# A change to a kernel

A Trainium2 kernel in raw Bass. Each change is traced through the code before it is run; then its result is given, and at the end why.

## The inputs

From the reference program:

~~~python
kernel_name = 'mk_metaformer_d1_conv_nhwc256_r4_212c16'
~~~

The reference program's inputs, by name, type and shape:

~~~text
x: float32 [8, 16, 16, 64]
L0_conv_w_in: float32 [64, 64]
L0_conv_b_in: float32 [64]
L0_conv_dw_kernel: float32 [3, 3, 1, 64]
L0_conv_dw_bias: float32 [64]
L0_conv_ln_gamma: float32 [64]
L0_conv_ln_beta: float32 [64]
L0_conv_w_off: float32 [64, 144]
L0_conv_b_off: float32 [144]
L0_conv_w_mask: float32 [64, 72]
L0_conv_b_mask: float32 [72]
L0_conv_w_out: float32 [64, 64]
L0_conv_b_out: float32 [64]
L0_ffn_Wr: float32 [64, 8]
L0_ffn_br: float32 [8]
L0_ffn_ln_g: float32 [8, 64]
L0_ffn_ln_b: float32 [8, 64]
L0_ffn_W1: float32 [8, 64, 256]
L0_ffn_b1: float32 [8, 256]
L0_ffn_W2: float32 [8, 256, 64]
L0_ffn_b2: float32 [8, 64]
~~~

## The kernel

This version passes the check below. Parts that the changes do not touch are left out, as marked.

~~~python
from contextlib import ExitStack
import concourse.bass as bass
from concourse import mybir
F32 = mybir.dt.float32
F16 = mybir.dt.float16
ALU = mybir.AluOpType
ACT = mybir.ActivationFunctionType
AX = mybir.AxisListType
P = 128
B, H, W, C = 8, 16, 16, 64
G, K2 = 8, 9
GC = C // G
Q = G // 2
S = G * K2
TILES = B * H * W // P
TP = 4
CHUNKS = TILES // TP
NT = TP * P
HW = H * W
CELLS, LOC = 4, 5
KC = H * CELLS
NV = GC * 2 * LOC
NP = Q * K2
PB = 6
FILLS = NP * TP // PB
FQ = FILLS // Q
QC = C // 2
E, HID = 8, 256
HC = HID // P
HR = 4
# ... lines 31 to 33 left out
Z_SCALE = 2.0 ** 8
W1_SCALE = 2.0 ** 6
TAP_SCALE = 2.0 ** 6
NR = 97
F_WH, F_WL, F_SQ, F_Y0, F_FR, F_CELL, F_LOW = range(7)
FW = K2 * 2
# ... lines 40 to 59 stand in the diff
def tables_done(a, r):
    return r if a == 0 else 2 + (NP + 2) * (a - 1) + PE_AT["table"][r] + 1 + r
def fills_done(n):
    return -(-n * TP // PB)
CI = {}
_at = 0
for _name, _n in (("ident", P), ("ubase", S), ("vbase", 2 * S), ("pix", H), ("loc", LOC), ("thr", CELLS - 1),
# ... lines 67 to 70 left out
def build(nc, x, affine, taps, biases, vectors, W1, b1, W2, b2, table, out):
    x_d = x.rearrange("b h w c -> (b h w) c").rearrange("(t p) c -> p t c", p=P)
    out_d = out.rearrange("b h w c -> (b h w) c").rearrange("(t p) c -> p t c", p=P)
    with ExitStack() as ctx:
        def sb(name, shape, dtype=F32):
            return ctx.enter_context(nc.sbuf_tensor(name, shape, dtype))
        def bank(name, banks=1):
            return ctx.enter_context(nc.psum_tensor(name, [P, banks * 512], F32))
        def sem(name):
            return ctx.enter_context(nc.semaphore(name))
# ... lines 81 to 87 left out
        dw_high = sb("dw_high", [P, K2, C], F16)
        dw_low = sb("dw_low", [P, K2, C], F16)
        dw_f = sb("dw_f", [C, K2, C])
        rows_in = sb("rows_in", [K2 + 2, C])
        cols = sb("cols", [C, K2 + 2])
# ... lines 93 to 99 left out
        own_row = sb("own_row", [P, 2, 3, QC], F16)
        row_below = sb("row_below", [P, 2, QC], F16)
# ... lines 102 to 109 left out
        w1_high = sb("w1_high", [P, E * HID], F16)
        w1_low = sb("w1_low", [NR, E * HID], F16)
        w2_s = sb("w2_s", [P, E * HC, C])
# ... lines 113 to 115 left out
        before = const[:, CI["before"][0]:CI["before"][1]]
# ... lines 117 to 121 left out
        sel_hi = sb("sel_hi", [P, FW, KC], F16)
        sel_lo = sb("sel_lo", [P, FW, KC], F16)
# ... lines 124 to 126 left out
        sel_row = sb("sel_row", [P, KC])
        sel_cell = sb("sel_cell", [P, KC])
        sel_sq = sb("sel_sq", [P, KC])
        sel_csq = sb("sel_csq", [P, KC])
        sel_u = sb("sel_u", [P, KC])
        coef_hi = sb("coef_hi", [P, KC])
        coef_lo = sb("coef_lo", [P, KC])
# ... lines 134 to 146 left out
        x1_t = sb("x1_t", [C + 1, NT])
        v = sb("v", [P, B, 3, Q, GC, 2, LOC], F16)
        px = sb("px", [P, TP * S])
        py = sb("py", [P, TP * S])
# ... lines 151 to 163 left out
        mx = sb("mx", [P, TP, Q, 2])
# ... lines 165 to 167 left out
        esum = sb("esum", [P, TP * Q, 2])
        esn = sb("esn", [P, TP * Q, 2])
        rsum = sb("rsum", [P, TP * Q, 2])
        feat = sb("feat", [P, TP, Q, P], F16)
        dl = sb("dl", [P, TP * S, LOC])
        wx = [sb(f"wx{r}", [P, NP, TP, 2 * LOC]) for r in range(2)]
# ... lines 174 to 180 stand in the diff
        out_s = x_tok
        y_st = sb("y_st", [P, TP, 6])
        y_mv = sb("y_mv", [P, TP, 2])
        y_ve = sb("y_ve", [P, 2, TP])
        y_r = sb("y_r", [P, 2, TP])
        y_s = sb("y_s", [P, TP])
# ... lines 187 to 202 left out
        h_all = sb("h_all", [P, HR, HC, 2 * P])
        h_t = [h_all[:, r, :, :] for r in range(HR)]
        w1_raw = h_all[0:C, :, :, :].rearrange("p r a n -> p (r a n)")
        bias_1 = h_all[C:C + 1, :, :, :].rearrange("p r a n -> p (r a n)")
# ... lines 207 to 212 left out
        m_lo = [bank(f"m_ps{r}") for r in range(2)]
        m_hi = bank("m_ps2", 2)
        m_ps = [m_lo[0][:], m_lo[1][:], m_hi[:, 0:512], m_hi[:, 512:1024]]
        s_x = sem("s_x")
        s_x_rest = sem("s_x_rest")
        s_tab = sem("s_tab")
# ... lines 219 to 224 stand in the diff
        s_dwd = sem("s_dwd")
        s_lnb_ps = sem("s_lnb_ps")
        s_bias = sem("s_bias")
        s_w1s = sem("s_w1s")
        s_w1h = sem("s_w1h")
        s_w1 = sem("s_w1")
        s_znl = sem("s_znl")
        s_chain = sem("s_chain")
        s_xn = sem("s_xn")
# ... lines 234 to 248 left out
        s_va = sem("s_va")
        s_vd = sem("s_vd")
# ... lines 251 to 256 left out
        s_feat = sem("s_feat")
# ... lines 258 to 267 left out
        s_ga_rd = sem("s_ga_rd")
        s_tree = sem("s_tree")
        s_tap = sem("s_tap")
        s_samp = sem("s_samp")
# ... lines 272 to 287 left out
        s_ht = sem("s_ht")
        s_y_mm = sem("s_y_mm")
# ... lines 290 to 297 left out
        def _(sp):
            sp.dma_start(x_tok[:, 0:TP, :], x_d[:, 0:TP, :]).then_inc(s_x, 16)
            sp.dma_start(const[:], table).then_inc(s_tab, 16)
            sp.dma_start(aff[:], affine).then_inc(s_wa, 16)
            sp.dma_start(rows_in[0:K2, :], taps.rearrange("o (k c) -> (o k) c", k=K2)).then_inc(s_wa, 16)
            sp.dma_start(rows_in[K2:K2 + 2, :], biases.rearrange("o (n c) -> (o n) c", n=2)).then_inc(s_wa, 16)
# ... lines 304 to 308 left out
            sp.dma_start(bias_1, b1).then_inc(s_wd, 16)
            sp.dma_start(w2_s[:].rearrange("p a c -> p (a c)"), W2).then_inc(s_wd, 16)
            sp.dma_start(b2_in[:], b2.rearrange("o (m r) -> (o m) r", r=2 * C)).then_inc(s_wd, 16)
# ... lines 312 to 316 left out
        def _(pool):
            steps = [0]
            def then(ins):
                steps[0] += 1
                ins.then_inc(s_tree, 1)
                pool.wait_ge(s_tree, steps[0])
            def input_rstd(a):
                pool.wait_ge(s_x_ve, a + 1)
                pool.tensor_tensor(x_rstd[:], x_ve[:], mhalf, ALU.pow).then_inc(s_x_rstd, 1)
            def conv_rstd(a):
                pool.wait_ge(s_c_ve, a + 1)
                pool.tensor_tensor(c_rstd[:], c_ve[:], mhalf, ALU.pow).then_inc(s_c_rstd, 1)
            def inner_rstd(d):
# ... lines 330 to 343 stand in the diff
                then(pool.tensor_tensor(yb[:, :, 0:2, :], yb[:, :, 0:2, :], yb[:, :, 2:4, :], ALU.add))
                then(pool.tensor_tensor(yb[:, :, 0, :], yb[:, :, 0, :], yb[:, :, 1, :], ALU.add))
                pool.tensor_tensor(out_s[:, d * TP + 2 * i:d * TP + 2 * i + 2, :], yb[:, :, 0, :], x2[:, 2 * i:2 * i + 2, :],
                                   ALU.add).then_inc(s_out, 1)
            pool.memset(xpad[:], 0.0)
            pool.memset(dw_low[:], 0.0)
            pool.memset(w_in_low[:], 0.0)
            pool.memset(bias[:], 0.0)
            pool.memset(ones[:], 1.0)
            pool.memset(xq_left[:], 0.0)
# ... lines 354 to 375 stand in the diff
                        conv_rstd(j + 1)
                    if has_d and n == POOL_AT["inner_rstd"]:
                        inner_rstd(j - 1)
                    if j + 2 < CHUNKS and n == POOL_AT["input_rstd"]:
                        input_rstd(j + 2)
# ... lines 381 to 387 stand in the diff
            chain = [0]
            def mark(ins):
                chain[0] += 1
                ins.then_inc(s_chain, 1)
                return chain[0]
            def link(ins):
                dve.wait_ge(s_chain, mark(ins))
            def selections():
# ... lines 396 to 401 left out
                dve.tensor_reduce(sel_in[:], by_f, axis=AX.X, op=ALU.add)
                link(dve.tensor_reduce(sel_own[:], by_f.rearrange("p f s -> p s f"), axis=AX.X, op=ALU.add))
# ... lines 404 to 419 left out
                for sel, coef in ((sel_hi, coef_hi), (sel_lo, coef_lo)):
                    ins = dve.tensor_tensor(sel[:], sel_own[:].unsqueeze(2).to_broadcast([P, FW, KC]),
                                            coef[:].unsqueeze(1).to_broadcast([P, FW, KC]), ALU.mult)
# ... lines 423 to 435 left out
            def input_stats(a):
                moments(x_st, x_mv, x_tok[:, a * TP:(a + 1) * TP, :])
                dve.tensor_scalar(x_ve[:], x_mv[:, :, 1], 1e-6, None, ALU.add).then_inc(s_x_ve, 1)
            def input_norm(a):
# ... lines 440 to 442 left out
                normalise(xn, x_tok[:, a * TP:(a + 1) * TP, :], x_mv, x_rstd, s_xn)
            def input_low(a):
# ... lines 445 to 449 left out
            def conv_stats(a):
# ... lines 451 to 453 left out
            def conv_norm(a):
                dve.wait_ge(s_c_rstd, a + 1)
                normalise(x1n, m_ps[2][:, 0:TP * C].rearrange("p (t c) -> p t c", c=C), c_mv, c_rstd, s_x1n)
            def project_low(a):
# ... lines 458 to 461 left out
                        image_bias[:], xq[0:C, i, 0:H, :], ALU.add, ALU.subtract)
                link(ins)
                dve.tensor_copy(xq_left[:, :, 0:H, 1:CELLS], xq[:, :, 0:H, CELLS - 1:W - 1:CELLS]).then_inc(s_xql, 1)
            def image_out(a):
                dve.wait_ge(s_vps, 2 * a + 2)
# ... lines 467 to 473 stand in the diff
            row = lambda f: feat[:].rearrange("p t q r -> p (t q) r")[:, :, f * FW:(f + 1) * FW]
            def positions(a):
                om = m_hi[:].rearrange("p (t n) -> p t n", t=TP)
                off = om[:, :, 0:2 * S].rearrange("p t (q g k o) -> p t q k g o", q=Q, g=2, k=K2)
                logit = om[:, :, 2 * S:3 * S].rearrange("p t (q g k) -> p t q g k", q=Q, g=2)
                dve.wait_ge(s_om, a + 1)
                for t in range(TP):
                    dve.tensor_tensor(by_tap(py)[:, t, :, :, :], off[:, t, :, :, :, 1],
                                      vbase[:, t % 2, :].rearrange("p (q k g) -> p q k g", q=Q, k=K2), ALU.add)
                for t in range(TP):
                    ins = dve.tensor_tensor(by_tap(px)[:, t, :, :, :], off[:, t, :, :, :, 0],
                                            ubase.rearrange("p (q k g) -> p q k g", q=Q, k=K2), ALU.add)
                n_pos = mark(ins)
                n_mx = mark(dve.tensor_reduce(mx[:], logit, axis=AX.X, op=ALU.max))
# ... lines 488 to 490 left out
                for t in range(TP):
                    ins = dve.tensor_tensor(by_tap(es)[:, t, :, :, :], logit[:, t, :, :, :].rearrange("p q g k -> p q k g"),
                                            mx[:, t, :, :].unsqueeze(2).to_broadcast([P, Q, K2, 2]), ALU.subtract)
# ... lines 494 to 500 left out
            def rows(a):
# ... lines 502 to 504 left out
                dve.wait_ge(s_zero, 2)
# ... lines 506 to 525 left out
                dve.tensor_tensor(row(F_WL), by_q(wf), row(F_WH), ALU.subtract).then_inc(s_feat, 1)
            def columns(a):
                n_a = mark(dve.tensor_scalar(edge_a[:], py[:], 1.0, 0.0, ALU.add, ALU.max))
                n_b = mark(dve.tensor_scalar(edge_b[:], py[:], -1.0, float(H), ALU.mult, ALU.add))
                dve.tensor_tensor(dl[:], uloc[:].unsqueeze(2).to_broadcast([P, TP * S, LOC]),
                                  loc.to_broadcast([P, TP * S, LOC]), ALU.subtract).then_inc(s_dl, 1)
                dve.wait_ge(s_chain, n_b)
                link(dve.scalar_tensor_tensor(edge[:], edge_b[:], 0.0, edge_a[:], ALU.max, ALU.min))
            def tap_weights(a):
                dve.wait_ge(s_ex, a + 1)
                exv = ex[:].rearrange("p (t q k g) -> p (t q) k g", t=TP, q=Q, k=K2)
                link(dve.tensor_reduce(esum[:], exv.rearrange("p q k g -> p q g k"), axis=AX.X, op=ALU.add))
                link(dve.reciprocal(rsum[:], esum[:]))
                link(dve.scalar_tensor_tensor(mask[:], edge[:], 1.0, ex[:], ALU.min, ALU.mult))
                link(dve.tensor_tensor(mask[:].rearrange("p (n k g) -> p n k g", k=K2, g=2),
                                       mask[:].rearrange("p (n k g) -> p n k g", k=K2, g=2),
                                       rsum[:].unsqueeze(2).to_broadcast([P, TP * Q, K2, 2]), ALU.mult))
                dve.wait_ge(s_hx, a + 1)
                if a > 1:
                    dve.wait_ge(s_ga_rd, FILLS * (a - 1))
                dve.tensor_tensor(wx[a % 2][:].rearrange("p n t (g l) -> p t n g l", g=2),
                                  dl[:].rearrange("p (t n g) l -> p t n g l", t=TP, g=2),
                                  mask[:].rearrange("p (t n g) -> p t n g", t=TP, g=2).unsqueeze(4)
                                  .to_broadcast([P, TP, NP, 2, LOC]), ALU.mult).then_inc(s_wx, 1)
            def weigh(j, m):
# ... lines 551 to 557 stand in the diff
                    ga_ps[m % 2][:, 0:PB * NV].rearrange("p (n c l) -> p n c l", n=PB, c=GC),
                    wx[j % 2][:].rearrange("p n t l -> p (n t) l")[:, m * PB:(m + 1) * PB, :]
# ... lines 560 to 571 stand in the diff
                dve.wait_ge(s_lnb_ps, q + 1)
                dve.tensor_tensor(bias_1[:, n], m_ps[1][C:C + 1, :], bias_1[:, n], ALU.add).then_inc(s_bias, 1)
            def keep_b2():
                dve.wait_ge(s_b2p, 1)
                dve.tensor_copy(b2_col[:], m_ps[0][:, 0:E // 2]).then_inc(s_b2, 1)
            def scale_w1():
                dve.wait_ge(s_lnb_ps, HR)
# ... lines 579 to 582 left out
            def low_w1():
                dve.wait_ge(s_w1h, 3)
                dve.wait_ge(s_bias, HR)
                dve.tensor_tensor(w1_low[0:C, :], w1_raw, w1_high[0:C, :], ALU.subtract)
                dve.scalar_tensor_tensor(w1_low[NR - 1:NR, :], bias_1, W1_SCALE, w1_low[C:C + 1, :],
                                         ALU.mult, ALU.subtract).then_inc(s_w1, 1)
            def residual(d):
# ... lines 590 to 597 left out
            def inner_norm(d):
# ... lines 599 to 603 left out
            def zn_low(d):
# ... lines 605 to 607 left out
            def route(d):
# ... lines 609 to 613 left out
                link(dve.tensor_reduce(lmax[:], lg[:], axis=AX.X, op=ALU.max))
# ... lines 615 to 624 left out
                dve.tensor_reduce(rank[:], cmp_gt[:], axis=AX.X, op=ALU.add)
                link(dve.tensor_reduce(rank_eq[:], cmp_eq[:], axis=AX.X, op=ALU.add))
                link(dve.tensor_tensor(rank[:], rank[:], rank_eq[:], ALU.add))
                link(dve.tensor_scalar(top[:], rank[:], 2.0, None, ALU.is_lt))
            def expert_weights(d):
                dve.wait_ge(s_lx, d + 1)
                link(dve.tensor_tensor(ptop[:], lx[:], top[:], ALU.mult))
                link(dve.tensor_reduce(psm[:], ptop[:], axis=AX.X, op=ALU.add))
                link(dve.reciprocal(prs[:], psm[:]))
                link(dve.tensor_tensor(wexp[:], ptop[:], prs[:].unsqueeze(2).to_broadcast([P, TP, E]), ALU.mult))
            def outputs_in(d, i):
# ... lines 636 to 642 left out
            def combine_last(i):
                d = CHUNKS - 1
                dve.wait_ge(s_y_rd, 2 * d + i + 1)
                link(dve.tensor_reduce(ysum[:], yb[:].rearrange("p t e c -> p t c e"), axis=AX.X, op=ALU.add))
                dve.tensor_tensor(out_s[:, d * TP + 2 * i:d * TP + 2 * i + 2, :], ysum[:], x2[:, 2 * i:2 * i + 2, :],
                                  ALU.add).then_inc(s_out, 1)
            def body(j, has_a, has_d):
                dve.wait_ge(s_wx, j + 1)
                for n in range(NP):
                    if has_d:
                        if n == DVE_AT["lane_sum"][Q - 1]:
                            lane_sum(j - 1, Q - 1)
                        if n == DVE_AT["residual"]:
                            residual(j - 1)
                        if n == DVE_AT["inner_norm"]:
                            inner_norm(j - 1)
                        if n == DVE_AT["zn_low"]:
                            zn_low(j - 1)
                        if n == DVE_AT["route"]:
                            route(j - 1)
                        if n == DVE_AT["expert_weights"]:
                            expert_weights(j - 1)
                        for i in range(2):
                            if n == DVE_AT["outputs_in"][i]:
                                outputs_in(j - 1, i)
                    if j + 2 < CHUNKS:
                        if n == DVE_AT["input_stats"]:
                            input_stats(j + 2)
                        if n == DVE_AT["input_norm"]:
                            input_norm(j + 2)
                    if has_a:
                        if n == DVE_AT["input_low"]:
                            input_low(j + 1)
                        if n == DVE_AT["conv_stats"]:
                            conv_stats(j + 1)
                        if n == DVE_AT["project_low"]:
                            project_low(j + 1)
                        if n == DVE_AT["conv_norm"]:
                            conv_norm(j + 1)
                        if n == DVE_AT["image_out"]:
                            image_out(j + 1)
                        if n == DVE_AT["positions"]:
                            positions(j + 1)
                        if n == DVE_AT["rows"]:
                            rows(j + 1)
                        if n == DVE_AT["columns"]:
                            columns(j + 1)
                        if n == DVE_AT["tap_weights"]:
                            tap_weights(j + 1)
                    for q in range(Q - 1):
                        if n == DVE_AT["lane_sum"][q]:
                            lane_sum(j, q)
                    if j == 0:
                        for q in range(HR):
                            if n == DVE_AT["bias_1"][q]:
                                add_bias_1(q)
                        if n == DVE_AT["b2"]:
                            keep_b2()
                        if n == DVE_AT["w1_scale"]:
                            scale_w1()
                        if n == DVE_AT["w1_low"]:
                            low_w1()
# ... lines 705 to 710 stand in the diff
            dve.tensor_copy(ident_h[:], ident).then_inc(s_ident, 1)
            by_half = ident[:, 0:P].rearrange("p (v q g c) -> p v g q c", v=2, q=Q, g=2)
            below = row_below[:].rearrange("p g (q c) -> p g q c", q=Q)
            own = own_row[:].rearrange("p g v (q c) -> p g v q c", q=Q)
            for g in range(2):
                for kind in range(2):
# ... lines 717 to 720 left out
            input_norm(0)
            dve.wait_ge(s_cols, 1)
            link(dve.tensor_copy(cols[:], m_ps[1][0:C, 0:K2 + 2]))
            link(dve.scalar_tensor_tensor(dw_f[:], ident[0:C, 0:C].unsqueeze(1).to_broadcast([C, K2, C]), TAP_SCALE,
                                          cols[:, 0:K2].unsqueeze(2).to_broadcast([C, K2, C]), ALU.mult, ALU.mult))
            dve.tensor_scalar(image_bias[:], cols[:, K2 + 1:K2 + 2], V_SCALE, None, ALU.mult)
            dve.tensor_copy(dw_high[C:P, :, :], dw_f[:])
            link(dve.tensor_copy(dw_high[0:C, :, :], dw_f[:]))
            dve.wait_ge(s_zero, 1)
            dve.tensor_tensor(dw_low[0:C, :, :], dw_f[:], dw_high[0:C, :, :], ALU.subtract)
            link(dve.tensor_scalar(bias[0:1, :], bias_raw[:], TAP_SCALE, None, ALU.mult))
            dve.scalar_tensor_tensor(bias[32:33, :], bias_raw[:], TAP_SCALE, bias[0:1, :], ALU.mult, ALU.subtract)
            dve.wait_ge(s_win, 1)
            dve.scalar_tensor_tensor(w_in_low[0:C, :], w_in_s, V_SCALE, w_in_high[0:C, :], ALU.mult, ALU.subtract).then_inc(s_dwd, 1)
            input_low(0)
            selections()
# ... lines 737 to 743 stand in the diff
            columns(0)
            tap_weights(0)
            for half in range(2):
                dve.tensor_scalar(w_r_high[half * C:(half + 1) * C, :], w_r[0:C, :], W1_SCALE, None, ALU.mult).then_inc(s_wr, 1)
            dve.wait_ge(s_wr, 2)
# ... lines 749 to 751 left out
            input_stats(1)
            input_norm(1)
            for j in range(CHUNKS):
                body(j, j + 1 < CHUNKS, j > 0)
            lane_sum(CHUNKS - 1, Q - 1)
            residual(CHUNKS - 1)
            inner_norm(CHUNKS - 1)
            zn_low(CHUNKS - 1)
            route(CHUNKS - 1)
            expert_weights(CHUNKS - 1)
            for i in range(2):
                outputs_in(CHUNKS - 1, i)
                combine_last(i)
        @block.scalar
        def _(act):
            def pad_image(a):
# ... lines 768 to 772 left out
            def project_high(a):
# ... lines 774 to 781 left out
            def image_out(a):
                act.wait_ge(s_vps, 2 * a + 1)
                for g in range(2):
                    ins = act.copy(
                        v[g * KC:(g + 1) * KC, 2 * a, :, :, :, :, :].rearrange("p v q c g l -> p (v q c) g l")[:, :, g, :],
                        m_ps[3][g * KC:(g + 1) * KC, 0:LOC * 3 * QC].rearrange("p (l n) -> p n l", l=LOC))
                ins.then_inc(s_va, 1)
            def conv_gelu(a):
                act.wait_ge(s_x1nT, a + 1)
                act.activation(x1_t[0:C, :], m_ps[3][0:C, :], ACT.Gelu, bias=bet, scale=gam).then_inc(s_x1t, 1)
            def tap_exp(a):
                act.wait_ge(s_es, a + 1)
                act.activation(ex[:], es[:], ACT.Exp).then_inc(s_ex, 1)
            def hat_x(a):
# ... lines 796 to 812 left out
            def samples_out(d):
                act.wait_ge(s_sT, d + 1)
                act.copy(samp_t[0:C, :], m_ps[1][0:C, :]).then_inc(s_st, 1)
            def zn_out(d):
# ... lines 817 to 819 left out
            def router_exp(d):
                act.wait_ge(s_le, d + 1)
                act.activation(lx[:], le[:], ACT.Exp).then_inc(s_lx, 1)
            def hidden(d, n):
                act.wait_ge(s_h, d * (2 * E) + n + 1)
                if n >= HR or d > 0:
                    act.wait_ge(s_y_mm, d * (2 * E) + n - HR + 1)
                act.activation(h_t[n % HR].rearrange("p a n -> p (a n)"), m_ps[n % 2], ACT.Gelu,
                               scale=1.0 / (W1_SCALE * Z_SCALE)).then_inc(s_ht, 1)
            def high_w1(n):
                if n < 2:
                    act.wait_ge(s_w1s, 1)
# ... lines 832 to 837 stand in the diff
                if i == 1 or d > 0:
                    act.wait_ge(s_yt, 2 * d + i)
                if i == 0 and d == 0:
                    act.wait_ge(s_b2, 1)
                for m in range(E // 2):
# ... lines 843 to 845 left out
            def body(j, has_a, has_d):
                for n in range(NP):
                    weights_out(j, n)
                    if has_a:
                        for r in range(2):
                            if n == PE_AT["table"][r]:
                                table_out(j + 1, r)
                    if has_d:
                        if n == ACT_AT["samples_out"]:
                            samples_out(j - 1)
                        if n == ACT_AT["zn_out"]:
                            zn_out(j - 1)
                    if has_a:
                        if n == ACT_AT["pad_image"]:
                            pad_image(j + 1)
                        if n == ACT_AT["project_high"]:
                            project_high(j + 1)
                        if n == ACT_AT["image_out"]:
                            image_out(j + 1)
                        if n == ACT_AT["conv_gelu"]:
                            conv_gelu(j + 1)
                        if n == ACT_AT["tap_exp"]:
                            tap_exp(j + 1)
                    if has_d and n == ACT_AT["router_exp"]:
                        router_exp(j - 1)
                    if has_a and n == ACT_AT["hat_x"]:
                        hat_x(j + 1)
                    if has_d:
                        for u in range(2 * E):
                            if n == ACT_AT["hidden"][u]:
                                hidden(j - 1, u)
                        for i in range(2):
                            if n == ACT_AT["outputs_out"][i]:
                                outputs_out(j - 1, i)
                    if j == 0:
                        for i in range(3):
                            if n == ACT_AT["w1_high"][i]:
                                high_w1(i)
            act.wait_ge(s_wa, N_WA)
            for half in range(2):
                ins = act.activation(w_in_high[half * C:(half + 1) * C, :], w_in_s, ACT.Copy, scale=V_SCALE)
            ins.then_inc(s_win, 1)
            act.wait_ge(s_zero, 1)
# ... lines 889 to 895 stand in the diff
            for r in range(2):
                table_out(0, r)
            hat_x(0)
            for j in range(CHUNKS):
                body(j, j + 1 < CHUNKS, j > 0)
            samples_out(CHUNKS - 1)
            zn_out(CHUNKS - 1)
            router_exp(CHUNKS - 1)
            for n in range(2 * E):
                if n == E:
                    outputs_out(CHUNKS - 1, 0)
                hidden(CHUNKS - 1, n)
            outputs_out(CHUNKS - 1, 1)
        @block.tensor
        def _(pe):
# ... lines 911 to 919 left out
            def input_t(a):
                pe.wait_ge(s_xn, a + 1)
                transposes(xn, m_ps[0]).then_inc(s_xnT, 1)
            def convolve(a, t):
                pe.wait_ge(s_xpad, a + 1)
                to = m_ps[2][:, t * C:(t + 1) * C]
                y0 = (t % 2) * (H // 2)
                for k in range(K2):
                    at = xpad[:, k % 3, t // 2, y0 + k // 3:y0 + k // 3 + H // 2, :].rearrange("c y x -> c (y x)")
                    pe.matmul(to, at, dw_high[:, k, :], start=(k == 0), stop=False)
                    pe.matmul(to, at, dw_low[:, k, :], start=False, stop=False)
                ins = pe.matmul(to, ones[:], bias[:], start=False, stop=True)
                if t == TP - 1:
                    ins.then_inc(s_conv, 1)
            def project(a):
                image = xpad[:, 1, :, 1:H + 1, :]
                pe.matmul(m_ps[3][0:C, :], w_in_high[:], image, start=True, stop=False)
# ... lines 937 to 953 stand in the diff
                for t in range(TP):
                    ins = pe.matmul(m_ps[2 + t // 2][:, 256 * (t % 2):256 * (t % 2) + 3 * S],
                                    x1_t[:, t * P:(t + 1) * P], w_om, start=True, stop=True)
                ins.then_inc(s_om, 1)
            def features_t(a, r):
                pe.wait_ge(s_feat, a + 1)
# ... lines 960 to 970 left out
            def weights_t(j, n):
                q, k = n // K2, n % K2
# ... lines 973 to 978 left out
            def gather(j, n):
                pe.wait_ge(s_wkl, units_done(j, n) + 1)
                pe.wait_ge(s_wkh, units_done(j, n) + 1)
                for t in range(TP):
                    slot = n * TP + t
                    m, at = slot // PB, slot % PB
                    if at == 0 and FILLS * j + m >= 2:
                        pe.wait_ge(s_ga_rd, FILLS * j + m - 1)
                    high, low, step = (v[:, 2 * j + t // 2, i, n // K2, :, :, :].rearrange("p c g l -> p (c g l)")
                                       for i in range(3))
                    w_h, w_l = (wk[n % WR][:, i, t * P:(t + 1) * P] for i in range(2))
                    to = ga_ps[m % 2][:, at * NV:(at + 1) * NV]
                    pe.matmul(to, w_h, high, start=True, stop=False)
                    pe.matmul(to, w_h, low, start=False, stop=False)
                    ins = pe.matmul(to, w_l, step, start=False, stop=True)
                    if at == PB - 1:
                        ins.then_inc(s_ga, 1)
            def samples_t(d):
                pe.wait_ge(s_samp, Q * (d + 1))
                transposes(samp[:].rearrange("p t g c -> p t (g c)"), m_ps[1]).then_inc(s_sT, 1)
            def project_out(d):
# ... lines 1000 to 1004 left out
            def router(d):
                pe.wait_ge(s_znl, d + 1)
                if d == 0:
                    pe.wait_ge(s_wr, 3)
                for t in range(TP):
                    to = m_ps[1][:, t * E:(t + 1) * E]
# ... lines 1011 to 1018 stand in the diff
                if q == 0:
                    pe.wait_ge(s_wd, N_WD)
                else:
                    pe.wait_ge(s_bias, q)
                for i in range(2):
                    e = 2 * q + i
                    ins = pe.matmul(m_ps[1][0:C + 1, i * HID:(i + 1) * HID], lnb_col[:, e, :],
# ... lines 1026 to 1032 stand in the diff
                    pe.wait_ge(s_znl, d + 1)
                if n == 1:
                    pe.wait_ge(s_lg_rd, d + 1)
                if n >= 2:
                    pe.wait_ge(s_ht, d * (2 * E) + n - 1)
                i, e = n // E, n % E
                for a in range(HC):
                    c0 = e * HID + a * P
                    pe.matmul(m_ps[n % 2][:, a * 2 * P:(a + 1) * 2 * P], w1_high[:, c0:c0 + P],
                              zn_both[:, i * 2 * P:(i + 1) * 2 * P], start=True, stop=False)
# ... lines 1043 to 1060 stand in the diff
                    for e in range(E // 2):
                        ins = pe.transpose(m_ps[2 + t][:, e * P:(e + 1) * P], y_sb[:, e, t * P:(t + 1) * P], ident)
                ins.then_inc(s_yt, 1)
            def body(j, has_a, has_d):
                for n in range(NP):
                    weights_t(j, n)
                    if n > 0:
                        gather(j, n - 1)
                    elif j > 0:
                        gather(j - 1, NP - 1)
                    if has_d:
                        if n == PE_AT["samples_t"]:
                            samples_t(j - 1)
# ... lines 1074 to 1080 stand in the diff
                        if n == PE_AT["b2"]:
                            columns_b2()
                        for q in range(HR):
                            if n == PE_AT["bias_1"][q]:
                                bias_product(q)
                    if has_a:
                        if n == PE_AT["input_t"]:
                            input_t(j + 1)
                        for t in range(TP):
                            if n == PE_AT["convolve"][t]:
                                convolve(j + 1, t)
                        if n == PE_AT["project"]:
                            project(j + 1)
                        for i in range(2):
                            if n == PE_AT["image_t"][i]:
                                image_t(j + 1, i)
                        if n == PE_AT["conv_t"]:
                            conv_t(j + 1)
                        if n == PE_AT["offsets"]:
                            offsets(j + 1)
                        for r in range(2):
                            if n == PE_AT["table"][r]:
                                features_t(j + 1, r)
                    if has_d:
# ... lines 1105 to 1112 stand in the diff
            pe.transpose(m_ps[1][0:C, 0:K2 + 2], rows_in[:], ident[0:K2 + 2, 0:K2 + 2]).then_inc(s_cols, 1)
            input_t(0)
            pe.wait_ge(s_dwd, 1)
            pe.wait_ge(s_xpad, 1)
            project(0)
            for t in range(TP):
                convolve(0, t)
            pe.wait_ge(s_ident, 2)
            image_t(0, 0)
            image_t(0, 1)
            conv_t(0)
            pe.wait_ge(s_zero, 2)
            offsets(0)
            for r in range(2):
                features_t(0, r)
            pe.wait_ge(s_sel, 1)
# ... lines 1129 to 1146 stand in the diff
    f = lambda n: np.ascontiguousarray(inputs[n])
    c = lambda n: f("L0_conv_" + n)
    m = lambda n: f("L0_ffn_" + n)
    with_bias = lambda w, b: np.concatenate([w, b[None, :]], 0)
    lnb = np.zeros((C, E, C + 1), np.float32)
    lnb[:, :, C] = m("ln_b").T
    return {
# ... lines 1154 to 1157 left out
        "taps": c("dw_kernel").reshape(1, K2 * C),
# ... lines 1159 to 1162 left out
        "W2": m("W2").reshape(E * HC, P, C).transpose(1, 0, 2).reshape(P, E * HC * C),
        "b2": m("b2").reshape(1, E * C),
        "table": shape_table(),
    }
def shape_table():
# ... lines 1168 to 1171 left out
    k = np.arange(K2)
    tap = lambda a: np.broadcast_to(a[:, None, :, None], (P, Q, K2, 2)).reshape(P, S)
# ... lines 1174 to 1177 left out
    put("loc", np.arange(LOC) - 1)
# ... lines 1179 to 1197 left out
~~~

## The check

Each version is built for the chip and then run in the instruction-level simulator with its race detector on. The run must end, and the outputs must be finite and agree with the reference within bounds. A version can fail by a data race, a semaphore race, a deadlock, NaN or inf, wrong values, a read of memory that it has not written, or a refusal by the build. The simulator fills memory that was never written with NaN and refuses most reads of bytes that still belong to an earlier tile. The race detector takes semaphore waits and drains, with what follows from them, as order. Queue order serves between TensorE's matmuls and transposes, except in the row-tile case below; on another engine it does not order a compute instruction's write after an earlier compute instruction's read, whatever the distance. It also counts as data races, when nothing orders them, two engines on one PSUM bank and 32-partition quadrant, reads included; two matmuls from different row tiles of one tiling mode into one bank and quadrant; and two Pool instructions in which different Q7 cores both read or both write the same 16 partitions, the cores being counted from each operand's start partition. A wait on an engine's compute instruction covers its earlier compute instructions. Most reads of SBUF or PSUM bytes last written under another tensor's name are refused, padding included.

## Change 1, to the kernel above

~~~diff
--- before.py
+++ after.py
@@ -40,20 +40,21 @@
 ONE = 7 * FW
 FINE = 2.0 ** 10
 ROUND = 1.5 * 2.0 ** 23
-PE_AT = {"input_t": 1, "convolve": [3, 3, 4, 4], "project": 4, "image_t": [6, 7], "conv_t": 8, "offsets": 10, "table": [16, 17],
-         "samples_t": 4, "project_out": 6, "experts_t": 9, "router": 11,
-         "expert_in": [12, 13, 14, 15, 16, 17, 18, 19, 21, 22, 23, 24, 25, 26, 27, 28],
-         "expert_out": [13, 14, 15, 16, 17, 18, 19, 20, 24, 25, 26, 27, 28, 29, 30, 31],
-         "outputs_t": [22, 33], "bias_1": [3, 5, 7, 9], "b2": 24}
-ACT_AT = {"pad_image": 2, "project_high": 5, "image_out": 8, "conv_gelu": 9, "tap_exp": 12, "hat_x": 13,
-          "samples_out": 5, "zn_out": 10, "router_exp": 12,
-          "hidden": [13, 13, 14, 15, 16, 17, 18, 19, 21, 22, 23, 24, 25, 26, 27, 28],
-          "outputs_out": [21, 32], "w1_high": [20, 22, 24]}
-DVE_AT = {"input_stats": 30, "input_norm": 32, "input_low": 2, "conv_stats": 4, "project_low": 5, "conv_norm": 7, "image_out": 8,
-          "positions": 10, "rows": 11, "columns": 12, "tap_weights": 15,
-          "lane_sum": [13, 22, 31, 3], "residual": 6, "inner_norm": 8, "zn_low": 10, "route": 11,
-          "expert_weights": 16, "bias_1": [4, 6, 8, 10], "b2": 25, "w1_scale": 11, "w1_low": 26, "outputs_in": [23, 34]}
-POOL_AT = {"tap_tree": [10, 19, 28, 0], "combine": [24, 35], "conv_rstd": 5, "inner_rstd": 7, "input_rstd": 31}
+PE_AT = {"input_t": 1, "convolve": [4, 4, 6, 6], "project": 6, "image_t": [9, 11], "conv_t": 13, "offsets": 15, "table": [26, 28],
+         "samples_t": 3, "project_out": 5, "experts_t": 8, "router": 11,
+         "expert_in": [11, 12, 13, 14, 17, 18, 19, 20, 22, 23, 24, 25, 27, 28, 29, 30],
+         "expert_out": [17, 18, 20, 22, 26, 27, 30, 32],
+         "outputs_t": [24, 33], "bias_1": [3, 5, 7, 9], "b2": 24}
+ACT_AT = {"pad_image": 2, "project_high": 7, "image_out": 10, "conv_gelu": 14, "tap_exp": 17, "hat_x": 22,
+          "samples_out": 4, "zn_out": 9, "router_exp": 17,
+          "hidden": [12, 13, 14, 15, 18, 19, 20, 21, 23, 24, 25, 26, 28, 29, 30, 31],
+          "outputs_out": [23, 32], "w1_high": [20, 22, 24]}
+DVE_AT = {"input_stats": 30, "input_norm": 32, "input_low": 2, "conv_stats": 8, "project_low": 8, "conv_norm": 10, "image_out": 12,
+          "positions": 16, "rows": 18, "columns": 20, "tap_weights": 23,
+          "lane_sum": [10, 19, 28, 1], "residual": 5, "inner_norm": 7, "zn_low": 9, "route": 12,
+          "expert_weights": 19, "bias_1": [4, 6, 8, 10], "b2": 25, "w1_scale": 11, "w1_low": 26, "outputs_in": [25, 34]}
+POOL_AT = {"tap_tree": [8, 16, 25, 34], "combine": [26, 35], "conv_rstd": 9, "inner_rstd": 6, "input_rstd": 31}
+FIRST = -(-6 * TP // PB)
 def units_done(j, n):
     ahead = sum(n > at for at in PE_AT["table"]) if j + 1 < CHUNKS else 0
     return 2 + (NP + 2) * j + n + ahead
@@ -174,7 +175,6 @@
         tab = [sb(f"tab{r}", [P, Q, NT], F16) for r in range(2)]
         wk = [sb(f"wk{r}", [P, 2, NT], F16) for r in range(WR)]
         prod = [sb(f"prod{r}", [P, K2, TP * NV]) for r in range(2)]
-        acc = sb("acc", [P, Q, TP * NV])
         samp = sb("samp", [P, TP, G, GC])
         samp_t = sb("samp_t", [C + 1, NT])
         x2 = sb("x2", [P, TP, C])
@@ -219,6 +219,7 @@
         s_wa = sem("s_wa")
         s_wd = sem("s_wd")
         s_zero = sem("s_zero")
+        s_vz = sem("s_vz")
         s_ident = sem("s_ident")
         s_sel = sem("s_sel")
         s_selc = sem("s_selc")
@@ -330,14 +331,11 @@
                 pool.wait_ge(s_y_ve, d + 1)
                 pool.tensor_tensor(y_r[:], y_ve[:], mhalf.unsqueeze(1).to_broadcast([P, 2, TP]), ALU.pow).then_inc(s_y_r, 1)
             def tap_tree(j, q):
-                pool.wait_ge(s_ga_rd, FILLS * j + FQ * (q + 1))
-                if j > 0:
-                    pool.wait_ge(s_samp, Q * (j - 1) + q + 1)
+                pool.wait_ge(s_ga_rd, FILLS * j + FQ * q + FIRST)
                 p = prod[q % 2]
-                then(pool.tensor_tensor(p[:, 0:4, :], p[:, 0:4, :], p[:, 4:8, :], ALU.add))
-                then(pool.tensor_tensor(p[:, 0:2, :], p[:, 0:2, :], p[:, 2:4, :], ALU.add))
+                then(pool.tensor_tensor(p[:, 0:3, :], p[:, 0:3, :], p[:, 3:6, :], ALU.add))
                 then(pool.tensor_tensor(p[:, 0, :], p[:, 0, :], p[:, 1, :], ALU.add))
-                pool.tensor_tensor(acc[:, q, :], p[:, 0, :], p[:, 8, :], ALU.add).then_inc(s_tap, 1)
+                pool.tensor_tensor(p[:, 5, :], p[:, 0, :], p[:, 2, :], ALU.add).then_inc(s_tap, 1)
             def combine(d, i):
                 pool.wait_ge(s_y_rd, 2 * d + i + 1)
                 then(pool.tensor_tensor(yb[:, :, 0:4, :], yb[:, :, 0:4, :], yb[:, :, 4:8, :], ALU.add))
@@ -354,22 +352,22 @@
             pool.memset(xq[:], 0.0).then_inc(s_zero, 1)
             pool.wait_ge(s_tab, N_TAB)
             input_rstd(0)
-            pool.memset(v[:], 0.0)
+            pool.wait_ge(s_xn, 1)
             pool.memset(feat[:, :, :, ONE:ONE + 1], 1.0)
             then(pool.memset(feat[:, :, :, ONE + 1:P], 0.0))
-            pool.memset(x1_t[C:C + 1, :], 1.0)
+            pool.memset(x1_t[C:C + 1, :], 1.0).then_inc(s_zero, 1)
+            pool.wait_ge(s_zero, 2)
+            conv_rstd(0)
+            pool.wait_ge(s_feat, 1)
             pool.memset(samp_t[C:C + 1, :], 1.0)
             pool.memset(zn_high[C:NR, :], Z_SCALE)
             pool.memset(w1_low[C:NR, :], 0.0).then_inc(s_zero, 1)
-            pool.wait_ge(s_zero, 2)
-            conv_rstd(0)
+            pool.wait_ge(s_zero, 3)
             input_rstd(1)
             for j in range(CHUNKS):
                 has_d = j > 0
                 for n in range(NP):
-                    if has_d and n == POOL_AT["tap_tree"][Q - 1]:
-                        tap_tree(j - 1, Q - 1)
-                    for q in range(Q - 1):
+                    for q in range(Q):
                         if n == POOL_AT["tap_tree"][q]:
                             tap_tree(j, q)
                     if j + 1 < CHUNKS and n == POOL_AT["conv_rstd"]:
@@ -381,7 +379,6 @@
                     for i in range(2):
                         if has_d and n == POOL_AT["combine"][i]:
                             combine(j - 1, i)
-            tap_tree(CHUNKS - 1, Q - 1)
             inner_rstd(CHUNKS - 1)
         @block.vector
         def _(dve):
@@ -467,7 +464,7 @@
                 for g in range(2):
                     ins = dve.tensor_copy(
                         v[g * KC:(g + 1) * KC, 2 * a + 1, :, :, :, :, :].rearrange("p v q c g l -> p (v q c) g l")[:, :, g, :],
-                        m_ps[0][g * KC:(g + 1) * KC, 0:LOC * 3 * QC].rearrange("p (l n) -> p n l", l=LOC))
+                        m_ps[3][g * KC:(g + 1) * KC, 0:LOC * 3 * QC].rearrange("p (l n) -> p n l", l=LOC))
                 ins.then_inc(s_vd, 1)
             by_tap = lambda t: t[:].rearrange("p (t q k g) -> p t q k g", t=TP, q=Q, k=K2)
             by_q = lambda t: t[:].rearrange("p (n s) -> p n s", s=FW)
@@ -551,7 +548,7 @@
                 dve.wait_ge(s_ga, FILLS * j + m + 1)
                 q, f = m // FQ, m % FQ
                 if f == 0 and (j > 0 or q >= 2):
-                    dve.wait_ge(s_tap, Q * j + q - 1)
+                    dve.wait_ge(s_samp, Q * j + q - 1)
                 dve.tensor_tensor(
                     prod[q % 2][:].rearrange("p k n -> p (k n)")[:, f * PB * NV:(f + 1) * PB * NV]
                     .rearrange("p (n c l) -> p n c l", n=PB, c=GC),
@@ -560,12 +557,13 @@
                     .unsqueeze(2).to_broadcast([P, PB, GC, 2 * LOC]), ALU.mult).then_inc(s_ga_rd, 1)
             def lane_sum(j, q):
                 dve.wait_ge(s_tap, Q * j + q + 1)
+                dve.wait_ge(s_ga_rd, FILLS * j + FQ * (q + 1))
                 if q == 0 and j > 0:
                     dve.wait_ge(s_sT, j)
                 for t in range(TP):
                     ins = dve.tensor_reduce(samp[:, t, 2 * q:2 * q + 2, :],
-                                            acc[:, q, t * NV:(t + 1) * NV].rearrange("p (c g l) -> p g c l", c=GC, g=2),
-                                            axis=AX.X, op=ALU.add)
+                                            prod[q % 2][:, 5:K2, t * NV:(t + 1) * NV]
+                                            .rearrange("p k (c g l) -> p g c k l", c=GC, g=2), axis=AX.XY, op=ALU.add)
                 ins.then_inc(s_samp, 1)
             def add_bias_1(q):
                 n = slice(q * 512, (q + 1) * 512)
@@ -705,6 +703,7 @@
                     for m in range(FILLS):
                         if (PB * m + PB - 1) // TP == n:
                             weigh(j, m)
+            dve.memset(v[:], 0.0).then_inc(s_vz, 1)
             dve.wait_ge(s_x, N_X)
             input_stats(0)
             dve.wait_ge(s_tab, N_TAB)
@@ -737,7 +736,7 @@
             conv_stats(0)
             project_low(0)
             conv_norm(0)
-            dve.wait_ge(s_zero, 2)
+            dve.wait_ge(s_vz, 1)
             image_out(0)
             positions(0)
             rows(0)
@@ -832,6 +831,7 @@
                     act.copy(w1_high[n * C:(n + 1) * C, :], w1_raw).then_inc(s_w1h, 1)
                 else:
                     act.wait_ge(s_bias, HR)
+                    act.wait_ge(s_zero, 3)
                     act.activation(w1_low[C:C + 1, :], bias_1, ACT.Copy, scale=W1_SCALE).then_inc(s_w1h, 1)
             def outputs_out(d, i):
                 act.wait_ge(s_y_mm, d * (2 * E) + (i + 1) * E)
@@ -889,7 +889,7 @@
             pad_image(0)
             act.wait_ge(s_dwd, 1)
             project_high(0)
-            act.wait_ge(s_zero, 2)
+            act.wait_ge(s_vz, 1)
             image_out(0)
             conv_gelu(0)
             tap_exp(0)
@@ -937,17 +937,19 @@
                 pe.matmul(m_ps[3][0:C, :], w_in_low[:], image, start=False, stop=True).then_inc(s_xp, 1)
             def image_t(a, i):
                 pe.wait_ge(s_xql, a + 1)
+                if i == 1:
+                    pe.wait_ge(s_va, a + 1)
                 for l in range(LOC):
                     here, below = ((xq[:, i, y:y + H, l - 1::CELLS] if l else xq_left[:, i, y:y + H, :])
                                    .rearrange("c y x -> c (y x)") for y in range(2))
                     for g in range(2):
-                        to = m_ps[3 - 3 * i][g * KC:(g + 1) * KC, l * 3 * QC:(l + 1) * 3 * QC]
+                        to = m_ps[3][g * KC:(g + 1) * KC, l * 3 * QC:(l + 1) * 3 * QC]
                         pe.matmul(to, here, own_row[:, g, :, :].rearrange("p v n -> p (v n)"), start=True, stop=False)
                         ins = pe.matmul(to[:, 2 * QC:3 * QC], below, row_below[:, g, :], start=False, stop=True)
                 ins.then_inc(s_vps, 1)
             def conv_t(a):
                 pe.wait_ge(s_x1n, a + 1)
-                pe.wait_ge(s_va, a + 1)
+                pe.wait_ge(s_vd, a + 1)
                 transposes(x1n, m_ps[3]).then_inc(s_x1nT, 1)
             def offsets(a):
                 pe.wait_ge(s_x1t, a + 1)
@@ -1011,8 +1013,7 @@
                     pe.matmul(to, zn_both[:, t * P:(t + 1) * P], w_r_high[:], start=True, stop=False)
                     ins = pe.matmul(to, zn_high[0:C, t * P:(t + 1) * P], w_r_low[:], start=False, stop=True)
                 ins.then_inc(s_lg, 1)
-            def experts_t(d, images):
-                pe.wait_ge(s_vd, images)
+            def experts_t(d):
                 pe.wait_ge(s_zn, d + 1)
                 transposes(zn, m_ps[0]).then_inc(s_znT, 1)
             def bias_product(q):
@@ -1026,7 +1027,6 @@
                                     w1_raw[:, e * HID:(e + 1) * HID], start=True, stop=True)
                 ins.then_inc(s_lnb_ps, 1)
             def columns_b2():
-                pe.wait_ge(s_vd, 2)
                 pe.transpose(m_ps[0][:, 0:E // 2], b2_in[:], ident[0:E // 2, 0:E // 2]).then_inc(s_b2p, 1)
             def expert_in(d, n):
                 if n == 0:
@@ -1043,18 +1043,20 @@
                     ins = pe.matmul(m_ps[n % 2][:, a * 2 * P:(a + 1) * 2 * P], w1_low[:, c0:c0 + P],
                                     zn_high[:, i * 2 * P:(i + 1) * 2 * P], start=False, stop=True)
                 ins.then_inc(s_h, 1)
-            def expert_out(d, n, chunks):
-                i, e = n // E, n % E
-                pe.wait_ge(s_ht, d * (2 * E) + n + 1)
-                if n == 0:
+            def expert_out(d, m, chunks):
+                i, e = 2 * m // E, 2 * m % E
+                pe.wait_ge(s_ht, d * (2 * E) + 2 * m + 2)
+                if m == 0:
                     pe.wait_ge(s_es, chunks)
-                if n == E:
+                if 2 * m == E:
                     pe.wait_ge(s_y_rd, 2 * d + 1)
-                rows, c0 = (e % 2) * C, (e // 2 % 2) * 2 * P
+                c0 = (e // 2 % 2) * 2 * P
                 for a in range(HC):
-                    ins = pe.matmul(m_ps[2 + e // 4][rows:rows + C, c0:c0 + 2 * P], w2_s[:, e * HC + a, :],
-                                    h_t[n % HR][:, a, :], start=(a == 0), stop=(a == HC - 1))
-                ins.then_inc(s_y_mm, 1)
+                    for r in range(2):
+                        ins = pe.matmul(m_ps[2 + e // 4][r * C:(r + 1) * C, c0:c0 + 2 * P], w2_s[:, (e + r) * HC + a, :],
+                                        h_t[(2 * m + r) % HR][:, a, :], start=(a == 0), stop=(a == HC - 1))
+                        if a == HC - 1:
+                            ins.then_inc(s_y_mm, 1)
             def outputs_t(d, i):
                 pe.wait_ge(s_ysb, 2 * d + i + 1)
                 for t in range(2):
@@ -1074,7 +1076,7 @@
                         if n == PE_AT["project_out"]:
                             project_out(j - 1)
                         if n == PE_AT["experts_t"]:
-                            experts_t(j - 1, min(j + 2, CHUNKS))
+                            experts_t(j - 1)
                         if n == PE_AT["router"]:
                             router(j - 1)
                     if j == 0:
@@ -1105,8 +1107,9 @@
                         for u in range(2 * E):
                             if n == PE_AT["expert_in"][u]:
                                 expert_in(j - 1, u)
-                            if n == PE_AT["expert_out"][u]:
-                                expert_out(j - 1, u, min(j + 2, CHUNKS))
+                        for m in range(E):
+                            if n == PE_AT["expert_out"][m]:
+                                expert_out(j - 1, m, min(j + 2, CHUNKS))
                         for i in range(2):
                             if n == PE_AT["outputs_t"][i]:
                                 outputs_t(j - 1, i)
@@ -1129,18 +1132,19 @@
             for j in range(CHUNKS):
                 if j == 1:
                     pe.wait_ge(s_w1, 1)
+                    pe.wait_ge(s_zero, 3)
                 body(j, j + 1 < CHUNKS, j > 0)
             gather(CHUNKS - 1, NP - 1)
             samples_t(CHUNKS - 1)
             project_out(CHUNKS - 1)
-            experts_t(CHUNKS - 1, CHUNKS)
+            experts_t(CHUNKS - 1)
             router(CHUNKS - 1)
             for i in range(2):
-                for n in range(E + 2):
-                    if n < E:
-                        expert_in(CHUNKS - 1, i * E + n)
-                    if n >= 2:
-                        expert_out(CHUNKS - 1, i * E + n - 2, CHUNKS)
+                for n in range(E):
+                    expert_in(CHUNKS - 1, i * E + n)
+                    if n in (3, 5, 7):
+                        expert_out(CHUNKS - 1, (i * E + n - 3) // 2, CHUNKS)
+                expert_out(CHUNKS - 1, (i * E + E - 2) // 2, CHUNKS)
                 outputs_t(CHUNKS - 1, i)
 def layout(inputs):
     import numpy as np
~~~

### Trace

**Step 1. Hunks in order.**
- The placement tables are rewritten. `expert_out` now has 8 entries, and `FIRST = -(-6 * TP // PB)` is new.
- `acc` is dropped and semaphore `s_vz` is added.
- `tap_tree` folds taps 0..5 in place in `prod` and writes `p[:, 5, :]`.
- Pool start: the memset of `v` leaves, there are waits on `s_xn` and `s_feat`, and `s_zero` now reaches 3. The fourth tree moves from the next body to n=34.
- DVE `image_out` reads `m_ps[3]` instead of `m_ps[0]`.
- `weigh` waits on `s_samp`. `lane_sum` reduces `prod[q % 2][:, 5:K2, ...]` over XY.
- DVE memsets `v`. Both `image_out(0)` calls are gated by `s_vz`.
- ACT `high_w1(2)` waits for `s_zero` 3.
- PE: `image_t` uses bank 3 twice, `conv_t` waits on `s_vd`, and `experts_t` and `columns_b2` lose `s_vd`. `expert_out` works in pairs, PE waits for `s_zero` 3 at j=1, and the tail loop is rewritten.

**Step 2. Tree arithmetic.** NP=36, FILLS=24, FQ=6, FIRST=24/6=4. Fills 0..3 of a lane hold 24 slots, which are taps 0..5. Pool adds 3:6 into 0:3, then 1 into 0, then writes 0+2 into 5. DVE sums 5, 6, 7, 8, so all nine taps are counted once. Fills 4 and 5 cover taps 6..8, disjoint from what Pool touches. Each of Pool's dependent steps goes through `then`, including the read of tap 5 before its overwrite.

**Step 3. Can `lane_sum` read unfinished taps 6..8?** It waits `s_tap` 4j+q+1 and `s_ga_rd` 24j+6(q+1). The second wait completes DVE's own fill 5 of that lane. Operand: strides g=5, c=10, k=320, l=1, so four free dims in and [P, 2, 8] out, all fp32. The SBUF page describes operands with the 4-D tensor layout, which this fits.

**Step 4. Reuse of `prod`.** `weigh` at f==0 waits `s_samp` 4j+q-1. For j=0, q=2 the value is 1, the sum of lane 0. For j=1, q=0 it is 3, lane 2 of chunk 0. For j=3, q=3 it is 14, lane 1 of chunk 3. Each is the previous user of that slot. Since `s_samp` follows `s_tap`, Pool has also finished.

**Step 5. Does DVE wait on something it issues later?** Fill m is weighed at n=(6m+5)//4, giving fills 5, 11, 17, 23 at 8, 17, 26, 35. Sums stand at 10, 19, 28 and at 1 of the next body. Lane 2 starts at fill 12, n=19, after sum 0 at n=10. Lane 0 of the next chunk starts at n=1, after the sum printed earlier in that iteration. Pool's trees at 8, 16, 25, 34 need fills 3, 9, 15, 21, weighed at 5, 14, 23, 32. No cycle.

**Step 6. Front of the next chunk.** PE 6 `project` feeds ACT 7 and DVE 8. PE 9 `image_t(0)` waits `s_xql` from DVE 8, which precedes that iteration's `weigh`. ACT 10 reads bank 3, and PE 11 waits `s_va` before overwriting it. DVE 12 reads it, and PE 13 `conv_t` waits `s_vd`. ACT and DVE reads of bank 3 are thus separated by PE. `conv_norm` at DVE 10 needs Pool 9, which needs DVE 8.

**Step 7. Bank 0 without the `s_vd` waits.** DVE no longer reads bank 0 in `image_out`. `experts_t` waits `s_zn` from DVE 7, after `input_low` at DVE 2. `columns_b2` at PE 24 follows `conv_t`'s `s_vd` wait in the same body. The next `input_t` waits `s_xn`, made at DVE 32 after `keep_b2` at 25.

**Step 8. Banks 2 and 3 against `outputs_in(…, 1)` at DVE 34.** `convolve` is at PE 4. `samples_t` at PE 3 waits for the fourth lane sum, at DVE 1 of this body, which lies after DVE 34 of the last one. In the tail, `samples_t(3)` waits `s_samp` 16, with the same effect.

**Step 9. Paired experts.** m=0 needs `s_ht` 16d+2, and the halves write rows 0..63 and 64..127. The two open groups are in different quadrants, which the Trainium skill's PSUM page says are independent for the first-matmul clear. K is 128 in both, so there is one row tile. `s_y_mm` rises for r=0 and then r=1, only on the last accumulation, so `hidden(4)` waiting for 1 frees slot 0 rightly. Middle: m=3 at PE 22 gives 8, ACT 23 evacuates, PE 24 transposes, DVE 25 reads, and PE 26 (m=4) waits `s_y_rd`. Last: m=7 at PE 32 needs `hidden(15)` at ACT 31.

**Step 10. Tail.** n=3, 5, 7 give m=0, 1, 2, and m=3 follows. `expert_in(6)` needs `hidden(4)`, which needs m=0, already issued. m=3 needs hidden 6 and 7, which need `s_y_mm` 3 and 4 from m=1. ACT's evacuation before `hidden(8)` needs 8, reached by m=3. The second half repeats this with m=4..7.

**Step 11. Start.** DVE's memset of `v` carries `s_vz`, awaited by ACT and by DVE before their writes. Pool waits `s_xn` 1 after issuing `input_rstd(0)`, so there is no cycle. `rows(0)` waits `s_zero` 2, given before Pool waits `s_feat` 1. PE's `offsets(0)` needs only `x1_t`, set at count 2. `samp_t`, `zn_high` and `w1_low` are set by count 3. PE waits for 3 at j=1, ACT before writing row C of `w1_low`, and DVE follows through `s_w1h` 3.

**Step 12. Orders the late fourth tree used to give.** Formerly `tap_tree(j-1, 3)` came after `combine(j-2, 1)` at Pool 35, so DVE's lane sum covered the combine's reads of `x2` before `residual`. Now the tree is at 34, ahead of that combine. Likewise `outputs_in(j-1, 1)` at DVE 34 rewrites `yb` after `combine(j-1, 0)` at Pool 26, while the tree awaited at DVE 28 is from Pool 25. For j=2 and 3 no `input_rstd` lies between. Whether `residual` and `outputs_in` wait on `s_out` themselves is in lines left out, so nothing printed shows a fault or closes this.

**Step 13. Placement of tables.** `tables_done` counts 27 weights before the first table and 29 plus one before the second, agreeing with 26 and 28. `features_t` at 26 follows `rows` at DVE 18. `hat_x` at ACT 22 follows `columns` at 20, and `tap_weights` at 23 follows it.

**Step 14. Weighing.** No printed line yields a cycle, a wrong count or a missing write. The riskiest new access is DVE's reduction over `prod` taps 5..8, tap 5 from Pool and taps 6..8 from DVE, closed by `dve.wait_ge(s_ga_rd, FILLS * j + FQ * (q + 1))` beside the `s_tap` wait. The remaining danger is a data race on `x2` or `yb` if the unseen waits are absent. The forecast is a pass.

Verdict before the run: it passes the check (chance of passing: 66 in 100).

### Result

The version passed the check. It also gave the right result on a Trainium2 chip.

## Why change 1 passed

A near version deadlocked:

~~~text
DeadlockException: Deadlock detected!
simulate(): machine quiescent with 23 timeline(s) still parked — deadlock:
  core 0 I-148: parked on SemWait { wait: SyncWait { sync_type: semaphore, id: 153, ant_name: Some("s_ga_rd"), wait_mode: sem_ge_imm, wait_value: Some(34), wait_reg: None }, receive_overhead_ns: 35 }
  core 0 I-1697: parked on SemWait { wait: SyncWait { sync_type: semaphore, id: 148, ant_name: Some("s_zh"), wait_mode: sem_ge_imm, wait_value: Some(50), wait_reg: None }, receive_overhead_ns: 4 }
[cut]
~~~

From that version to this one (the hunks that bear on the fault; 2 others are left out):

~~~diff
--- before.py
+++ after.py
@@ -41,15 +41,15 @@
 FINE = 2.0 ** 10
 ROUND = 1.5 * 2.0 ** 23
-PE_AT = {"input_t": 1, "convolve": [4, 4, 6, 6], "project": 6, "image_t": [9, 10], "conv_t": 12, "offsets": 14, "table": [26, 28],
+PE_AT = {"input_t": 1, "convolve": [4, 4, 6, 6], "project": 6, "image_t": [9, 11], "conv_t": 13, "offsets": 15, "table": [26, 28],
          "samples_t": 3, "project_out": 5, "experts_t": 8, "router": 11,
          "expert_in": [11, 12, 13, 14, 17, 18, 19, 20, 22, 23, 24, 25, 27, 28, 29, 30],
-         "expert_out": [16, 18, 20, 22, 26, 27, 30, 32],
+         "expert_out": [17, 18, 20, 22, 26, 27, 30, 32],
          "outputs_t": [24, 33], "bias_1": [3, 5, 7, 9], "b2": 24}
-ACT_AT = {"pad_image": 2, "project_high": 7, "image_out": 11, "conv_gelu": 13, "tap_exp": 17, "hat_x": 22,
+ACT_AT = {"pad_image": 2, "project_high": 7, "image_out": 10, "conv_gelu": 14, "tap_exp": 17, "hat_x": 22,
           "samples_out": 4, "zn_out": 9, "router_exp": 17,
           "hidden": [12, 13, 14, 15, 18, 19, 20, 21, 23, 24, 25, 26, 28, 29, 30, 31],
           "outputs_out": [23, 32], "w1_high": [20, 22, 24]}
 DVE_AT = {"input_stats": 30, "input_norm": 32, "input_low": 2, "conv_stats": 8, "project_low": 8, "conv_norm": 10, "image_out": 12,
-          "positions": 15, "rows": 18, "columns": 20, "tap_weights": 23,
+          "positions": 16, "rows": 18, "columns": 20, "tap_weights": 23,
           "lane_sum": [10, 19, 28, 1], "residual": 5, "inner_norm": 7, "zn_low": 9, "route": 12,
           "expert_weights": 19, "bias_1": [4, 6, 8, 10], "b2": 25, "w1_scale": 11, "w1_low": 26, "outputs_in": [25, 34]}
@@ -465,5 +465,5 @@
                     ins = dve.tensor_copy(
                         v[g * KC:(g + 1) * KC, 2 * a + 1, :, :, :, :, :].rearrange("p v q c g l -> p (v q c) g l")[:, :, g, :],
-                        m_ps[0][g * KC:(g + 1) * KC, 0:LOC * 3 * QC].rearrange("p (l n) -> p n l", l=LOC))
+                        m_ps[3][g * KC:(g + 1) * KC, 0:LOC * 3 * QC].rearrange("p (l n) -> p n l", l=LOC))
                 ins.then_inc(s_vd, 1)
             by_tap = lambda t: t[:].rearrange("p (t q k g) -> p t q k g", t=TP, q=Q, k=K2)
@@ -938,9 +938,11 @@
             def image_t(a, i):
                 pe.wait_ge(s_xql, a + 1)
+                if i == 1:
+                    pe.wait_ge(s_va, a + 1)
                 for l in range(LOC):
                     here, below = ((xq[:, i, y:y + H, l - 1::CELLS] if l else xq_left[:, i, y:y + H, :])
                                    .rearrange("c y x -> c (y x)") for y in range(2))
                     for g in range(2):
-                        to = m_ps[3 - 3 * i][g * KC:(g + 1) * KC, l * 3 * QC:(l + 1) * 3 * QC]
+                        to = m_ps[3][g * KC:(g + 1) * KC, l * 3 * QC:(l + 1) * 3 * QC]
                         pe.matmul(to, here, own_row[:, g, :, :].rearrange("p v n -> p (v n)"), start=True, stop=False)
                         ins = pe.matmul(to[:, 2 * QC:3 * QC], below, row_below[:, g, :], start=False, stop=True)
@@ -948,5 +950,5 @@
             def conv_t(a):
                 pe.wait_ge(s_x1n, a + 1)
-                pe.wait_ge(s_va, a + 1)
+                pe.wait_ge(s_vd, a + 1)
                 transposes(x1n, m_ps[3]).then_inc(s_x1nT, 1)
             def offsets(a):
@@ -1012,6 +1014,5 @@
                     ins = pe.matmul(to, zn_high[0:C, t * P:(t + 1) * P], w_r_low[:], start=False, stop=True)
                 ins.then_inc(s_lg, 1)
-            def experts_t(d, images):
-                pe.wait_ge(s_vd, images)
+            def experts_t(d):
                 pe.wait_ge(s_zn, d + 1)
                 transposes(zn, m_ps[0]).then_inc(s_znT, 1)
@@ -1077,5 +1077,5 @@
                             project_out(j - 1)
                         if n == PE_AT["experts_t"]:
-                            experts_t(j - 1, min(j + 2, CHUNKS))
+                            experts_t(j - 1)
                         if n == PE_AT["router"]:
                             router(j - 1)
~~~

The tables put `experts_t` at PE 8 and `image_t` at 9 and 11. No wait at 8 may therefore need the new chunk's images. Here `experts_t(d)` waits only on `s_zn`, and the images stay off bank 0. Both use `m_ps[3]`, kept apart by `pe.wait_ge(s_va, a + 1)` and, before `conv_t`, `pe.wait_ge(s_vd, a + 1)`.

The near version kept image 1 in bank 0 and had `experts_t(j - 1, min(j + 2, CHUNKS))` wait `s_vd`. In body 1 that is `s_vd >= 3`, given by DVE's `image_out(2)`. That needs `s_vps` 6 from `image_t(2, 1)`, which PE issues at 10, behind its own wait: a cycle, read from the code.

The message fits. PE stops after gather unit 7, 32 slots, so five fills of chunk 1 finish and `s_ga_rd` stops at 29. Pool's `tap_tree(1, 1)` waits 24 + 6 + 4 = 34, likely I-148. The `s_zh` wait for 50 rests on lines left out, and the cut message does not show PE's own wait.

The kernel before the change was safe with `image_t` at 6 and 7 and `experts_t` at 9.

The trace in hindsight. The forecast was right. Steps 6 and 7 decided it: bank 3 is handed over by `s_va` and `s_vd`, and bank 0 loses its image reader. Step 7 treated the removed `s_vd` waits only as race protection; it did not note that one kept at PE 8 would wait on PE's own later `image_t`. Step 12 rested on left-out lines about `x2` and `yb`; the simulator pass settles that its race detector finds no race there, though which line orders them is still unprinted. Step 3's operand, with four free dims, is settled as accepted by the build.

To carry over. When a placement table moves a PE block ahead of the matmuls that feed another engine, check each wait left in that block: it must not need work PE issues later. If the wait is removed, check that the bank it guarded has no remaining reader left unordered.
